# A change to a kernel

A Trainium2 kernel in raw Bass for eight cores. Each change is traced through the code before it is run; then its result is given, and at the end why.

## The inputs

From the reference program:

~~~python
kernel_name = 'mk_audio_tower_d1_tok_audfeat512_r4_d1e34b'
~~~

The reference program's inputs, by name, type and shape, before any split over the cores:

~~~text
x: float32 [32, 256, 23]
L0_tok_W: float32 [128, 115]
L0_tok_b: float32 [128]
L0_tok_gamma: float32 [128]
L0_tok_beta: float32 [128]
L0_attn_W_dq: float32 [128, 64]
L0_attn_W_uq: float32 [64, 128]
L0_attn_W_qr: float32 [64, 16]
L0_attn_W_dkv: float32 [128, 85]
L0_attn_W_ukv: float32 [85, 256]
L0_attn_W_kr: float32 [128, 16]
L0_attn_W_o: float32 [128, 128]
L0_attn_q_ln_g: float32 [64]
L0_attn_q_ln_b: float32 [64]
L0_attn_kv_ln_g: float32 [85]
L0_attn_kv_ln_b: float32 [85]
L0_ffn_gw1: float32 [128, 64]
L0_ffn_gb1: float32 [64]
L0_ffn_gw2: float32 [64, 8]
L0_ffn_gb2: float32 [8]
L0_ffn_we1: float32 [8, 128, 256]
L0_ffn_be1: float32 [8, 256]
L0_ffn_we2: float32 [8, 256, 128]
L0_ffn_be2: float32 [8, 128]
~~~

## The kernel

This version passes the check below. Parts that the changes do not touch are left out, as marked.

~~~python
from contextlib import ExitStack
import numpy as np
import concourse.bass as bass
from concourse import mybir
F32 = mybir.dt.float32
F32R = mybir.dt.float32r
BF16 = mybir.dt.bfloat16
ALU = mybir.AluOpType
ACT = mybir.ActivationFunctionType
AX = mybir.AxisListType
CORES = 8
B_ALL, T_IN, D_IN = 32, 256, 23
B = B_ALL // CORES
CTX = 5
T = T_IN - (CTX - 1)
TILE = T // 2
K_IN = CTX * D_IN
K_PAD = 120
D = 128
N_TOK = B * T
CH = 2 * T
N_CH = N_TOK // CH
CONV_CH = B_ALL * T // CH
CT = CH // TILE
HEADS, DH, R = 8, 16, 2
DQ = DH + R
Q_PROJ, KV_PROJ = D // 2, 2 * D // 3
ROT = HEADS * R
EXPERTS, HID = 8, 256
EPS = 1e-5
SCALE = float(1.0 / np.sqrt(np.float32(DQ)))
STACK = 3 * DQ
SLOT = 64
PROJ_W = 3 * D + 4 * ROT
STAT_W = D + Q_PROJ + KV_PROJ + 1
FRAME_PARTS = (1, 1, 2, 3, 3, 3, 3)
RING = 3
FOLD = 10
W_PIECES = 8
UNITS = N_CH * EXPERTS
LAG = 4
GROUPS = ((0, 1), (1, B))
WARM = (8, 5, 8, 3, 8, 11, 6, 8, 8, 4)
BUSY = {"slots": 1, "stack": 0, "maxima": 2, "masked": 0, "values": 1, "row": 3}
PREPARED = 10
PACK = (("wdq", D, Q_PROJ), ("wdkv", D, KV_PROJ + 1), ("wkr", D, 2 * ROT), ("wo_t", D, D), ("eye", 128, 128),
        ("centre", D, D), ("wq_raw", Q_PROJ, D + 2 * ROT), ("wk_raw", KV_PROJ, 2 * D), ("q_gb", Q_PROJ, 2),
        ("kv_gb", KV_PROJ, 2))
FFN_PACK = (("be1", D, 2 * EXPERTS), ("gw1", D, 64), ("gb1", 64, 1), ("gw2", 65, EXPERTS))
TOKEN_PACK = (("trig", TILE, 2 * 4 * ROT), ("rank", TILE, EXPERTS))
R_EXP, R_DIFF, R_END = 2, 13, 24
def width(pack):
    return sum(cols for _, _, cols in pack)
def columns(tile, pack):
    views, at = {}, 0
    for name, rows, cols in pack:
        views[name] = tile[0:rows, at:at + cols]
        at += cols
    return views
def wait(eng, sem, value):
    if value > 0:
        eng.wait_ge(sem, value)
def build(nc, A, out):
    ctx = ExitStack()
    with ctx:
        def sb(name, shape, dt=F32, where=ctx):
            return where.enter_context(nc.sbuf_tensor(name, shape, dt))
        def sem(name):
            return ctx.enter_context(nc.semaphore(name))
# ... lines 70 to 81 left out
        bn_mv = sb("bn_mv", [D, 2])
        w1_hi = sb("w1_hi", [D, EXPERTS * HID], F32R)
        w1_lo = sb("w1_lo", [D, EXPERTS * HID], F32R)
        w2_hi = sb("w2_hi", [D, EXPERTS * HID], F32R)
        w2_lo = sb("w2_lo", [D, EXPERTS * HID], F32R)
        gw1_hi = sb("gw1_hi", [D, 64], F32R)
        gw1_lo = sb("gw1_lo", [D, 64], F32R)
        half4 = sb("half4", [TILE, CT])
# ... lines 90 to 117 left out
        total = [sb(f"total{i}", [D, CH]) for i in range(N_CH)]
        x_tok = [sb(f"x_tok{i}", [TILE, 2, 2, HEADS, DQ]) for i in range(2)]
        rope = [sb(f"rope{i}", [TILE, 2, 2, 2, ROT]) for i in range(2)]
        stack = [sb(f"stack{i}", [128, 2, 4, T], F32R) for i in range(2)]
        neg_max = [sb(f"neg_max{i}", [TILE, 2, 2, 4]) for i in range(2)]
        neg_max_t = [sb(f"neg_max_t{i}", [HEADS, T], F32R) for i in range(2)]
        sq2 = sb("sq2", [TILE, CT, D])
        wk_g = sb("wk_g", [KV_PROJ, 2 * D])
        with ExitStack() as raw_mem:
            w1_raw = sb("w1_raw", [D, EXPERTS * HID], where=raw_mem)
            w2_raw = sb("w2_raw", [D, EXPERTS * HID], where=raw_mem)
            pick_raw = sb("pick_raw", [2 * EXPERTS, EXPERTS + 1, D], where=raw_mem)
            ones = sb("ones", [128, TILE], where=raw_mem)
            bq_wide = sb("bq_wide", [Q_PROJ, TILE], where=raw_mem)
            yq_t = sb("yq_t", [Q_PROJ, D], where=raw_mem)
            yk_t = sb("yk_t", [KV_PROJ, D], where=raw_mem)
            wq_g = sb("wq_g", [Q_PROJ, D + 2 * ROT], where=raw_mem)
        act_f = [sb(f"act_f{i}", [D, 2, CH]) for i in range(2)]
        act_hi = [sb(f"act_hi{i}", [D, 2, CH], F32R) for i in range(2)]
        act_lo = [sb(f"act_lo{i}", [D, 2, CH], F32R) for i in range(2)]
        with ExitStack() as conv_mem:
            def cb(name, shape, dt=F32):
                return sb(name, shape, dt, conv_mem)
            frames = cb("frames", [K_PAD, B_ALL * T])
            relu_own = cb("relu_own", [D, N_TOK])
            relu_other = [cb(f"relu_other{i}", [D, CH]) for i in range(RING)]
        with ExitStack() as even_mem:
            p0 = [sb("p0_0", [TILE, 4, 2, T], where=even_mem)]
            p1 = [sb("p1_0", [TILE, 4, 2, TILE], where=even_mem)]
        act_f.append(sb("act_f2", [D, 2, CH]))
        act_hi.append(sb("act_hi2", [D, 2, CH], F32R))
        act_lo.append(sb("act_lo2", [D, 2, CH], F32R))
        p0.append(sb("p0_1", [TILE, 4, 2, T]))
        p1.append(sb("p1_1", [TILE, 4, 2, TILE]))
        o_sb = sb("o_sb", [D, 2, T])
        o_rec = sb("o_rec", [TILE, 16, 1])
        o_tok = sb("o_tok", [TILE, 2, D])
        o_feat = sb("o_feat", [D, T])
        with ExitStack() as square_mem:
            squares = sb("squares", [TILE, 2 * B, STAT_W], where=square_mem)
        stack.append(sb("stack2", [128, 2, 4, T], F32R))
        W, F, K = columns(pack, PACK), columns(ffn_pack, FFN_PACK), columns(token_pack, TOKEN_PACK)
        wdq, wdkv, wkr, wo_t, eye, centre = (W[n] for n in ("wdq", "wdkv", "wkr", "wo_t", "eye", "centre"))
        wq_raw, wk_raw, q_gb, kv_gb = (W[n] for n in ("wq_raw", "wk_raw", "q_gb", "kv_gb"))
# ... lines 162 to 166 left out
        ps = ctx.enter_context(nc.psum_tensor("ps", [128, 8, 512], F32))
        def bank(k, rows, cols, at=0):
            return ps[0:rows, k, at:at + cols]
        def spread_bank(n):
            return BC if n < EXPERTS else BC + n % 2
        TR = 0
        Y = (0, 4, 0, 0)
        S, P, M0, M1 = 2, 4, 6, 7
        G = (0, 1)
        BC, UP = 0, 2
        DOWN = (7, 6)
        (s_conv_in, s_pack, s_token, s_masks, s_ffn_in, s_pick, s_raw1, s_raw2, s_pool_c, s_idle, s_rowsum, s_wide, s_prepared, s_prep, s_fold, s_fold_hi,
         s_fold_lo, s_conv, s_relu, s_bn, s_normed, s_normed1, s_hs_hi, s_hs_lo, s_hs_lo1, s_stat, s_square, s_proj,
         s_scaled, s_x, s_pool, s_rope, s_slot_hi, s_slot_lo, s_tr, s_tr_act, s_tr_dve, s_score, s_max, s_mt, s_mt_out,
         s_m_dma0, s_m_dma1, s_st, s_exp, s_masked, s_v, s_pv, s_o_out, s_ot, s_rec, s_o_norm, s_nt, s_nt_out, s_wo,
         s_resid, s_cen, s_sq2, s_chain2, s_var2, s_pow, s_root, s_varis, s_xn, s_xt, s_xh, s_xl, s_gate, s_gh, s_logit, s_router, s_rexp,
         s_ct, s_ct_out, s_bc, s_up, s_gelu, s_high0, s_high1, s_low0, s_low1, s_down, s_weighed, s_total, s_out0, s_out1, s_wsplit,
         s_gsplit, s_picked, s_be2, s_cell) = (sem(n) for n in (
            "s_conv_in s_pack s_token s_masks s_ffn_in s_pick s_raw1 s_raw2 s_pool_c s_idle s_rowsum s_wide s_prepared s_prep s_fold s_fold_hi "
            "s_fold_lo s_conv s_relu s_bn s_normed s_normed1 s_hs_hi s_hs_lo s_hs_lo1 s_stat s_square s_proj "
            "s_scaled s_x s_pool s_rope s_slot_hi s_slot_lo s_tr s_tr_act s_tr_dve s_score s_max s_mt s_mt_out "
            "s_m_dma0 s_m_dma1 s_st s_exp s_masked s_v s_pv s_o_out s_ot s_rec s_o_norm s_nt s_nt_out s_wo "
            "s_resid s_cen s_sq2 s_chain2 s_var2 s_pow s_root s_varis s_xn s_xt s_xh s_xl s_gate s_gh s_logit s_router s_rexp "
            "s_ct s_ct_out s_bc s_up s_gelu s_high0 s_high1 s_low0 s_low1 s_down s_weighed s_total s_out0 s_out1 s_wsplit "
            "s_gsplit s_picked s_be2 s_cell").split())
        s_frames = [sem(f"s_frames{k}") for k in range(len(FRAME_PARTS))]
        s_m_dma, s_out = (s_m_dma0, s_m_dma1), (s_out0, s_out1)
        def relu_out(c):
            return relu_own[:, c * CH:c * CH + CH] if c < N_CH else relu_other[c % RING][:, :]
        def group_tiles(g):
            return slice(2 * GROUPS[g][0], 2 * GROUPS[g][1])
        def group(x, g):
            return x[:, GROUPS[g][0] * T:GROUPS[g][1] * T]
        def chunk(x, c):
            return x[:, c * CH:c * CH + CH]
        block = ctx.enter_context(nc.Block())
        @block.sync
        def _(sp):
            at = 0
            for n, s_part_in in zip(FRAME_PARTS, s_frames):
                cols = slice(at * CH, (at + n) * CH)
                sp.dma_start(frames[:, cols], A["frames"][:, cols]).then_inc(s_part_in, 16)
                at += n
            sp.dma_start(pick_raw[:, :, :], A["pick"]).then_inc(s_pick, 16)
            sp.dma_start(token_pack[:, :], A["token_pack"]).then_inc(s_token, 16)
            sp.dma_start(masks[:, :, :], A["masks"]).then_inc(s_masks, 16)
            sp.dma_start(w1_raw[:, :], A["we1"]).then_inc(s_raw1, 16)
            sp.dma_start(w2_raw[:, :], A["we2"]).then_inc(s_raw2, 16)
            sp.dma_start(ffn_pack[:, :], A["ffn_pack"]).then_inc(s_ffn_in, 16)
            for b in range(B):
                p = b % 2
                sp.wait_ge(s_mt_out, b + 1)
                for half in range(2):
                    row = SLOT * half + STACK
                    sp.dma_start(stack[b % 3][row:row + 1, 0, :, :].bitcast(F32),
                                 neg_max_t[p][4 * half:4 * half + 4, :].bitcast(F32)).then_inc(s_m_dma[p], 16)
            for c in range(N_CH):
                halves = 1 + c // (N_CH - 1)
                for k in range(halves):
                    cols = slice(k * CH // halves, (k + 1) * CH // halves)
                    sp.wait_ge(s_total, 1 + c + k)
                    sp.dma_start(chunk(out, c)[:, cols], total[c][:, cols]).then_inc(s_out[c], 16)
            for c in range(N_CH):
                sp.wait_ge(s_out[c], 16 * (1 + c // (N_CH - 1)))
        @block.gpsimd
        def _(pool):
# ... lines 233 to 249 left out
            def prepare():
                done = 0
                def step(ins):
                    nonlocal done
                    done += 1
                    ins.then_inc(s_prepared, 1)
                    pool.wait_ge(s_prepared, done)
                pool.wait_ge(s_rowsum, 2)
                for w, n, c in ((wdq, Q_PROJ, 11), (wdkv, KV_PROJ, 13)):
                    step(pool.tensor_scalar(vecs[:, c + 1:c + 2], vecs[:, c:c + 1], -1.0 / n, None, ALU.mult))
                    step(pool.tensor_scalar(w[:, 0:n], w[:, 0:n], vecs[:, c + 1:c + 2], None, ALU.add))
                for w, at in ((wq_raw, D), (wkr, 0)):
                    a = w[:, at:at + ROT].rearrange("p (h r) -> p r h", r=R)
                    r = w[:, at + ROT:at + 2 * ROT].rearrange("p (h r) -> p r h", r=R)
                    step(pool.tensor_scalar(r[:, 0], a[:, 1], -1.0, None, ALU.mult))
                    step(pool.tensor_copy(r[:, 1], a[:, 0]))
                step(pool.tensor_scalar(wq_g[:, :], wq_raw, q_gb[:, 0:1], None, ALU.mult))
                step(pool.tensor_scalar(wk_g[:, :], wk_raw, kv_gb[:, 0:1], None, ALU.mult))
                assert done == PREPARED
            prepare()
            def split_weights(k):
                first = k < W_PIECES
                if k % W_PIECES == 0:
                    pool.wait_ge(s_raw1 if first else s_raw2, 16)
                raw, hi, lo = (w1_raw, w1_hi, w1_lo) if first else (w2_raw, w2_hi, w2_lo)
                n = EXPERTS * HID // W_PIECES
                cols = slice(k % W_PIECES * n, k % W_PIECES * n + n)
                pool.tensor_copy(hi[:, cols], raw[:, cols]).then_inc(s_wsplit, 1)
                pool.wait_ge(s_wsplit, 2 * k + 1)
                pool.tensor_tensor(lo[:, cols], raw[:, cols], hi[:, cols].bitcast(F32), ALU.subtract)\
                    .then_inc(s_wsplit, 1)
            def rotate(b):
                q = b % 2
                pool.wait_ge(s_scaled, 2 * b + 2)
                ra = rope[q][:, :, :, :, :].rearrange("p t s a r -> p (t s a r)")
                pool.tensor_tensor(ra, ra, trig, ALU.mult).then_inc(s_pool, 1)
                pool.wait_ge(s_pool, b + 1)
                rr = rope[q][:, :, :, :, :].rearrange("p t s a (h r) -> p (t s) a h r", r=R)
                pool.tensor_tensor(x_tok[q][:, :, :, :, DH:].rearrange("p t s h r -> p (t s) h r"),
                                   rr[:, :, 0], rr[:, :, 1], ALU.add).then_inc(s_rope, 1)
            def causal(b, parts):
                p = b % 2
                for k in parts:
                    units, t = ((2, p1[p][:, :, :, :]), (4, p0[p][:, 0:2, :, 0:TILE]), (6, p0[p][:, 2:4, :, 0:TILE]))[k]
                    wait(pool, s_masked, 3 * b + k)
                    pool.wait_ge(s_exp, 6 * b + units)
                    pool.tensor_tensor(held[:, 0:1], held[:, 1:2], held[:, 1:2], ALU.mult)
                    v = t.rearrange("p a b q -> p (a b) q")
                    pool.affine_select(out=v, in_=v, compare_op=ALU.is_ge, fill=0.0, base=0,
                                       pattern=[[0, v.shape[1]], [1, TILE]], channel_multiplier=-1)\
                        .then_inc(s_masked, 1)
            def gate_power(c):
                pool.wait_ge(s_var2, c + 1)
                pool.tensor_tensor(st2[:, 1, :], st2[:, 3, :], half4[:, :], ALU.pow).then_inc(s_pow, 1)
# ... lines 304 to 312 left out
            split_weights(2)
            pool.wait_ge(s_token, 16)
            rotate(0)
            for k in range(3, 8):
                split_weights(k)
            rotate(1)
            for k in range(8, 11):
                split_weights(k)
            pool.wait_ge(s_ffn_in, 16)
            pool.tensor_copy(gw1_hi[:, :], gw1).then_inc(s_gsplit, 1)
            pool.wait_ge(s_gsplit, 1)
            pool.tensor_tensor(gw1_lo[:, :], gw1, gw1_hi[:, :].bitcast(F32), ALU.subtract).then_inc(s_gsplit, 1)
            pool.wait_ge(s_picked, 1)
            pool.tensor_tensor(be2_lo[:, :], pick_raw[:, EXPERTS, :], pick[:, EXPERTS, :].bitcast(F32), ALU.subtract)\
                .then_inc(s_be2, 1)
            for i in range(1, B):
                if i + 1 < B:
                    rotate(i + 1)
                if i >= 2:
                    causal(i - 2, (2,))
                split_weights(9 + 2 * i)
                if i + 1 < B:
                    split_weights(10 + 2 * i)
                causal(i - 1, (0, 1))
            gate_power(0)
            causal(B - 2, (2,))
            causal(B - 1, (0, 1, 2))
            def low(n):
                p = n % 3
                pool.wait_ge(s_high0, n + 1)
                pool.tensor_tensor(act_lo[p][:, 0, :], act_f[p][:, 0, :], act_hi[p][:, 0, :].bitcast(F32),
                                   ALU.subtract).then_inc(s_low0, 1)
            for n in range(UNITS):
                low(n)
                if n == 1:
                    gate_power(1)
        @block.scalar
        def _(act):
            act.dma_start(conv_in[:, :], A["conv_in"]).then_inc(s_conv_in, 16)
# ... lines 352 to 355 left out
            for c in range(CONV_CH):
                act.wait_ge(s_conv, c + 1)
                if c >= N_CH + RING:
                    act.wait_ge(s_bn, c - RING + 1)
                act.activation(relu_out(c), bank(c % 4, D, CH), ACT.Relu, bias=conv_bias).then_inc(s_relu, 1)
                if c == 4:
                    act.wait_ge(s_pack, 16)
# ... lines 363 to 377 left out
            def square(g):
                act.wait_ge(s_stat, g + 1)
                tiles = group_tiles(g)
                act.activation(squares[:, tiles, :], ps[0:TILE, tiles, 0:STAT_W], ACT.Square).then_inc(s_square, 1)
            def token_root(g):
                act.wait_ge(s_varis, g + 1)
                tiles = group_tiles(g)
                act.activation(sums[:, :, tiles], varis[:, :, tiles], ACT.Sqrt).then_inc(s_root, 1)
# ... lines 386 to 417 left out
            def values_out(b):
                act.wait_ge(s_pv, b + 1)
                wait(act, s_ot, b)
                act.activation(o_sb[:, :, :], bank(M0, D, 2 * T).rearrange("p (a b) -> p a b", a=2), ACT.Identity)\
                    .then_inc(s_o_out, 1)
            def feat_out(b):
                act.wait_ge(s_nt, b + 1)
                wait(act, s_wo, b)
                act.activation(o_feat[:, :], bank(M1, D, T), ACT.Identity).then_inc(s_nt_out, 1)
            def gate_square(c):
                act.wait_ge(s_cen, c + 1)
                act.activation(sq2[:, :, :], bank(G[c], TILE, 4 * D).rearrange("p (a b) -> p a b", a=4), ACT.Square,
                               scale=float(D ** -0.5)).then_inc(s_sq2, 1)
            def gate_high(c):
                act.wait_ge(s_xt, c + 1)
                act.activation(chunk(xh, c), bank(G[c], D, CH), ACT.Identity).then_inc(s_xh, 1)
            def gate_relu(c):
                act.wait_ge(s_gate, c + 1)
                wait(act, s_logit, c)
                act.activation(gh[0:64, :], bank(G[c], 64, CH), ACT.Relu, bias=gb1).then_inc(s_gh, 1)
            def router_exp(c):
                act.wait_ge(s_router, R_END * c + R_EXP)
                act.activation(rt[0][:, :, :], rt[1][:, :, :], ACT.Exp).then_inc(s_rexp, 1)
            def router_tanh(c):
                act.wait_ge(s_router, R_END * c + R_DIFF)
                act.activation(rs[:, 4, :], rs[:, 3, :], ACT.Tanh, scale=0.5).then_inc(s_rexp, 1)
            def combine_out(c):
                act.wait_ge(s_ct, c + 1)
                act.activation(comb_t[c][:, :], bank(G[c], 2 * EXPERTS, CH), ACT.Identity).then_inc(s_ct_out, 1)
# ... lines 447 to 497 left out
            router_exp(0)
            act.activation(warm[:, 0:1], cell[:, 0:1], ACT.Gelu)
            def gelu(n):
                e, p = n % EXPERTS, n % 3
                wait(act, s_low0, n - 2)
                wait(act, s_low1, n - 2)
                for half in range(2):
                    act.wait_ge(s_up, 2 * n + half + 1)
                    act.activation(act_f[p][:, half, :], bank(UP + 2 * (n % 2) + half, D, CH), ACT.Gelu,
                                   bias=be1[:, 2 * e + half:2 * e + half + 1]).then_inc(s_gelu, 1)
            def high(n):
                p = n % 3
                act.wait_ge(s_weighed, n + 1)
                wait(act, s_down, n - 2)
                for half in range(2):
                    act.activation(act_hi[p][:, half, :], act_f[p][:, half, :], ACT.Identity)\
                        .then_inc((s_high0, s_high1)[half], 1)
            gelu(0)
            gelu(1)
            values_out(z)
            router_tanh(0)
            gelu(2)
            combine_out(0)
            feat_out(z)
            high(0)
            high(1)
            gate_square(1)
            for n in range(3, UNITS):
                gelu(n)
                if n == 8:
                    combine_out(1)
                high(n - 1)
                if n == 3:
                    gate_high(1)
                if n == 4:
                    gate_relu(1)
                if n == 5:
                    router_exp(1)
                if n == 7:
                    router_tanh(1)
            high(UNITS - 1)
        @block.vector
        def _(dve):
            V = nc.vector
            count = {}
            def link(ins, s=s_prep):
                count[s] = count.get(s, 0) + 1
                ins.then_inc(s, 1)
                dve.wait_ge(s, count[s])
# ... lines 547 to 611 left out
                def per_token(k, shape):
                    return rstd[:, k, t0:t0 + 2].rearrange("p (t a) -> p t a", a=1).to_broadcast(shape)
# ... lines 614 to 650 left out
            def normalise(b):
                dve.wait_ge(s_ot, b + 1)
                wait(dve, s_nt, b)
                o = bank(M1, TILE, 512).rearrange("p (a c) -> p a c", c=32)
                V.reciprocal(o_rec[:, :, :], o[:, :, DH:DH + 1]).then_inc(s_rec, 1)
                dve.wait_ge(s_rec, b + 1)
                V.tensor_tensor(o_tok[:, :, :].rearrange("p t (a d) -> p (t a) d", d=DH), o[:, :, 0:DH],
                                o_rec[:, :, :].to_broadcast([TILE, 16, DH]), ALU.mult).then_inc(s_o_norm, 1)
            def residual(b):
                dve.wait_ge(s_wo, b + 1)
                hb = h[:, b * T:(b + 1) * T]
                V.scalar_tensor_tensor(hb, bank(M0, D, T), o_bias[:, :], hb, op0=ALU.add, op1=ALU.add)\
                    .then_inc(s_resid, 1)
            def gate_var(c):
                dve.wait_ge(s_sq2, c + 1)
                V.tensor_reduce(st2[:, 0, :], sq2[:, :, :], AX.X, ALU.add).then_inc(s_chain2, 1)
                dve.wait_ge(s_chain2, 4 * c + 1)
                V.tensor_scalar(st2[:, 3, :], st2[:, 0, :], EPS, None, ALU.add).then_inc(s_var2, 1)
            def gate_rstd(c):
                r, w, v = (st2[:, k, :] for k in (1, 2, 3))
                dve.wait_ge(s_pow, c + 1)
                V.tensor_tensor(w, r, r, ALU.mult).then_inc(s_chain2, 1)
                dve.wait_ge(s_chain2, 4 * c + 2)
                V.scalar_tensor_tensor(w, w, -0.5, v, op0=ALU.mult, op1=ALU.mult).then_inc(s_chain2, 1)
                dve.wait_ge(s_chain2, 4 * c + 3)
                V.scalar_tensor_tensor(r, w, 1.5, r, op0=ALU.add, op1=ALU.mult).then_inc(s_chain2, 1)
            def gate_norm(c):
                dve.wait_ge(s_chain2, 4 * c + 4)
                wait(dve, s_xt, c)
                V.tensor_tensor(xn[:, :, :], bank(G[c], TILE, 4 * D).rearrange("p (a b) -> p a b", a=4),
                                st2[:, 1, :].rearrange("p (a b) -> p a b", b=1).to_broadcast([TILE, CT, D]),
                                ALU.mult).then_inc(s_xn, 1)
            def gate_low(c):
                dve.wait_ge(s_xh, c + 1)
                V.tensor_tensor(chunk(xl, c), bank(G[c], D, CH), chunk(xh, c).bitcast(F32), ALU.subtract)\
                    .then_inc(s_xl, 1)
            def router(c, ops):
                shape = [TILE, CT, EXPERTS]
                logits = bank(G[c], TILE, CT * EXPERTS).rearrange("p (t e) -> p t e", e=EXPERTS)
                t = [x[:, :, :] for x in rt]
                r = [rs[:, k, :] for k in range(6)]
                ranks = rank.rearrange("p (a e) -> p a e", a=1).to_broadcast(shape)
                def over(v):
                    return v.rearrange("p (t a) -> p t a", a=1).to_broadcast(shape)
                def first_largest(k, v, top, sel, tmp):
                    if k == 1:
                        return V.tensor_tensor(sel, v, over(top), ALU.is_equal)
                    if k == 2:
                        return V.tensor_tensor(sel, sel, ranks, ALU.mult)
                    if k == 3:
                        return V.tensor_reduce(tmp, sel, AX.X, ALU.max)
                    return V.tensor_tensor(sel, sel, over(tmp), ALU.is_equal)
                for k in ops:
                    if k == 0:
                        dve.wait_ge(s_logit, c + 1)
                        op = V.tensor_reduce(r[0], logits, AX.X, ALU.max)
                    else:
                        dve.wait_ge(s_router, R_END * c + k)
                    if k == 1:
                        op = V.tensor_tensor(t[1], logits, over(r[0]), ALU.subtract)
                    elif k == R_EXP:
                        dve.wait_ge(s_rexp, 2 * c + 1)
                        op = V.tensor_reduce(r[0], t[0], AX.X, ALU.max)
                    elif k == 3:
                        op = V.tensor_reduce(r[2], t[0], AX.X, ALU.add)
                    elif 4 <= k < 8:
                        op = first_largest(k - 3, t[0], r[0], t[3], r[1])
                    elif k == 8:
                        op = V.scalar_tensor_tensor(t[4], t[3], -2.0, t[0], op0=ALU.mult, op1=ALU.add)
                    elif k == 9:
                        op = V.reciprocal(r[5], r[2])
                    elif k == 10:
                        op = V.tensor_reduce(r[2], t[4], AX.X, ALU.max)
                    elif k == 11:
                        op = V.tensor_tensor(r[3], r[2], r[0], ALU.subtract)
                    elif k == R_DIFF - 1:
                        op = V.tensor_tensor(r[3], r[3], r[5], ALU.mult)
                    elif R_DIFF <= k < R_DIFF + 4:
                        op = first_largest(k - R_DIFF + 1, t[4], r[2], t[5], r[1])
                    elif k == 17:
                        dve.wait_ge(s_rexp, 2 * c + 2)
                        op = V.tensor_scalar(r[1], r[4], -0.5, 0.5, ALU.mult, ALU.add)
                    elif k == 18:
                        op = V.tensor_scalar(r[2], r[4], 0.5, 0.5, ALU.mult, ALU.add)
                    elif k == 19:
                        op = V.tensor_tensor(t[0], t[3], over(r[1]), ALU.mult)
                    elif k == 20:
                        op = V.tensor_tensor(t[1], t[5], over(r[2]), ALU.mult)
                    elif k == 21:
                        op = V.tensor_tensor(t[2], t[0], t[1], ALU.add)
                    elif k == 22:
                        wait(dve, s_ct, c)
                        op = V.tensor_copy(cat[:, :, 0:EXPERTS], t[2])
                    elif k == 23:
                        op = V.tensor_tensor(cat[:, :, EXPERTS:], t[2], cat[:, :, 0:EXPERTS].bitcast(F32), ALU.subtract)
                    op.then_inc(s_router, 1)
# ... lines 747 to 797 left out
            router(0, range(R_EXP))
            residual(B - 2)
            def weigh(n):
                p = n % 3
                dve.wait_ge(s_gelu, 2 * n + 2)
                dve.wait_ge(s_bc, n + 1)
                share = bank(spread_bank(n), D, CH).rearrange("p (a b) -> p a b", a=1).to_broadcast([D, 2, CH])
                V.tensor_tensor(act_f[p][:, :, :], act_f[p][:, :, :], share, ALU.mult).then_inc(s_weighed, 1)
            def low(n):
                p = n % 3
                dve.wait_ge(s_high1, n + 1)
                V.tensor_tensor(act_lo[p][:, 1, :], act_f[p][:, 1, :], act_hi[p][:, 1, :].bitcast(F32),
                                ALU.subtract).then_inc(s_low1, 1)
            def finish(c):
                halves = 1 + c // (N_CH - 1)
                dve.wait_ge(s_resid, B)
                dve.wait_ge(s_down, EXPERTS * (c + 1))
                for k in range(halves):
                    cols = slice(k * CH // halves, (k + 1) * CH // halves)
                    V.tensor_tensor(total[c][:, cols], bank(DOWN[c], D, CH)[:, cols], chunk(h, c)[:, cols], ALU.add)\
                        .then_inc(s_total, 1)
            router(0, range(R_EXP, R_END))
            normalise(z)
            weigh(0)
            weigh(1)
            residual(z)
            low(0)
            gate_var(1)
            weigh(2)
            gate_rstd(1)
            low(1)
            gate_norm(1)
            route = {4: range(R_EXP), 5: range(R_EXP, 10), 6: range(10, 17), 7: range(17, R_END)}
            for n in range(3, UNITS):
                weigh(n)
                low(n - 1)
                if n == 3:
                    gate_low(1)
                router(1, route.get(n, ()))
                if n == EXPERTS + 3:
                    finish(0)
            low(UNITS - 1)
            finish(1)
        @block.tensor
        def _(pe):
            mm = nc.tensor.matmul
            def three(dst, w_hi, w_lo, x_hi, x_lo, first=True, last=True):
                mm(dst, w_hi, x_hi, start=first, stop=False)
                mm(dst, w_hi, x_lo, start=False, stop=False)
                return mm(dst, w_lo, x_hi, start=False, stop=last)
# ... lines 848 to 863 left out
            def keep_warm(n, k):
                for _ in range(n):
                    mm(bank(k, 128, 512), idle[:, 0:128], idle[:, :], start=True, stop=True)
# ... lines 867 to 881 left out
            def stat(g):
                pe.wait_ge((s_hs_lo, s_hs_lo1)[g], 1)
                pe.wait_ge(s_fold_lo, 4 if g == 0 else 7)
                tiles = group_tiles(g)
                for j in range(tiles.start, tiles.stop):
                    t = slice(j * TILE, (j + 1) * TILE)
                    last = three(bank(j, TILE, STAT_W), hs_hi[:, t], hs_lo[:, t], stat_hi[:, :], stat_lo[:, :])
                last.then_inc(s_stat, 1)
# ... lines 890 to 963 left out
            def values(b):
                q = b % 2
                wait(pe, s_resid, b)
                if b == 0:
                    pe.wait_ge(s_fold_lo, 8)
                keep_warm(BUSY["masked"], M0)
                pe.wait_ge(s_masked, 3 * b + 3)
                pe.wait_ge(s_v, b + 1)
                o = bank(M0, D, 2 * T).rearrange("p (g t) -> p g t", g=2)
                for g in range(2):
                    for j in range(4):
                        mm(o[32 * j:32 * j + 32, g], v_ones[b][:, 0, 4 * g + j, :], p0[q][:, j, g, :],
                           start=g == 0, stop=False, skip_group_check=True)
                    for j in range(4):
                        last = mm(o[32 * j:32 * j + 32, g, TILE:], v_ones[b][:, 1, 4 * g + j, :],
                                  p1[q][:, j, g, :], start=False, stop=True, skip_group_check=True)
                last.then_inc(s_pv, 1)
            def values_t(b):
                wait(pe, s_nt_out, b)
                keep_warm(BUSY["values"], M1)
                pe.wait_ge(s_o_out, b + 1)
                for t in range(2):
                    for g in range(2):
                        last = nc.tensor.transpose(bank(M1, TILE, D, (2 * t + g) * D),
                                                   o_sb[:, g, t * TILE:t * TILE + TILE], eye)
                last.then_inc(s_ot, 1)
            def normed_t(b):
                pe.wait_ge(s_o_norm, b + 1)
                for t in range(2):
                    last = nc.tensor.transpose(bank(M1, D, TILE, t * TILE), o_tok[:, t, :], eye[0:TILE, 0:TILE])
                last.then_inc(s_nt, 1)
            def output(b):
                pe.wait_ge(s_nt_out, b + 1)
                mm(bank(M0, D, T), wo_t, o_feat[:, :], start=True, stop=True).then_inc(s_wo, 1)
            def gate_centre(c):
                pe.wait_ge(s_resid, 2 * c + 2)
                if c == 0:
                    pe.wait_ge(s_tr_act, 2 * B)
                    pe.wait_ge(s_tr_dve, 2 * B)
                for j in range(CT):
                    t = slice(c * CH + j * TILE, c * CH + (j + 1) * TILE)
                    last = mm(bank(G[c], TILE, D, j * D), h[:, t], centre, start=True, stop=True)
                last.then_inc(s_cen, 1)
            def gate_t(c):
                pe.wait_ge(s_xn, c + 1)
                for j in range(CT):
                    last = nc.tensor.transpose(bank(G[c], D, TILE, j * TILE), xn[:, j, :], eye[0:TILE, 0:TILE])
                last.then_inc(s_xt, 1)
            def gate(c):
                pe.wait_ge(s_xl, c + 1)
                if c == 0:
                    pe.wait_ge(s_gsplit, 2)
                three(bank(G[c], 64, CH), gw1_hi[:, :], gw1_lo[:, :], chunk(xh, c), chunk(xl, c)).then_inc(s_gate, 1)
            def logits(c):
                pe.wait_ge(s_gh, c + 1)
                for j in range(CT):
                    last = mm(bank(G[c], TILE, EXPERTS, EXPERTS * j), gh[:, j * TILE:j * TILE + TILE], gw2,
                              start=True, stop=True)
                last.then_inc(s_logit, 1)
            def combine_t(c):
                pe.wait_ge(s_router, R_END * (c + 1))
                for j in range(CT):
                    last = mm(bank(G[c], 2 * EXPERTS, TILE, j * TILE), cat[:, j, :], eye_r[:, :], start=True, stop=True)
                last.then_inc(s_ct, 1)
            def up(n):
                c, e = divmod(n, EXPERTS)
                if n < 2:
                    pe.wait_ge(*((s_mt_out, B), (s_exp, 6 * B))[n])
                    pe.wait_ge(s_wsplit, 4 * W_PIECES)
                for half in range(2):
                    wait(pe, s_gelu, 2 * (n - 2) + half + 1)
                    cols = slice(e * HID + half * D, e * HID + half * D + D)
                    three(bank(UP + 2 * (n % 2) + half, D, CH), w1_hi[:, cols], w1_lo[:, cols],
                          chunk(xh, c), chunk(xl, c)).then_inc(s_up, 1)
            def spread(n):
                c, e = divmod(n, EXPERTS)
                pe.wait_ge(s_ct_out, c + 1)
                if n == 0:
                    pe.wait_ge(s_picked, 1)
                wait(pe, s_weighed, n if n <= EXPERTS else n - 1)
                mm(bank(spread_bank(n), D, CH), pick[:, e, :], comb_t[c][:, :], start=True, stop=True).then_inc(s_bc, 1)
            def bias(c):
                pe.wait_ge(s_be2, 1)
                pe.wait_ge(s_ct_out, c + 1)
                pe.wait_ge(*((s_nt_out, B), (s_resid, B))[c])
                mm(bank(DOWN[c], D, CH), pick[:, EXPERTS, :], comb_t[c][:, :], start=True, stop=False)
                mm(bank(DOWN[c], D, CH), be2_lo[:, :], comb_t[c][:, :], start=False, stop=False)
            def down(n):
                c, e = divmod(n, EXPERTS)
                for half in range(2):
                    pe.wait_ge((s_low0, s_low1)[half], n + 1)
                    cols = slice(e * HID + half * D, e * HID + half * D + D)
                    last = three(bank(DOWN[c], D, CH), w2_hi[:, cols], w2_lo[:, cols],
                                 act_hi[n % 3][:, half, :], act_lo[n % 3][:, half, :],
                                 False, e == EXPERTS - 1 and half == 1)
                last.then_inc(s_down, 1)
            pe.wait_ge(s_relu, CONV_CH)
            stat(0)
# ... lines 1062 to 1144 left out
            normed_t(z - 1)
            up(0)
            output(z - 1)
            up(1)
            values(z)
            up(2)
            values_t(z)
            up(3)
            combine_t(0)
            spread(0)
            normed_t(z)
            spread(1)
            output(z)
            spread(2)
            for n in range(UNITS):
                if n + LAG < UNITS:
                    up(n + LAG)
                if n == 0:
                    gate_centre(1)
                if n == 1:
                    gate_t(1)
                if n == 2:
                    gate(1)
                if n == 5:
                    combine_t(1)
                if n % EXPERTS == 0:
                    bias(n // EXPERTS)
                down(n)
                if n + 3 < UNITS:
                    spread(n + 3)
                if n == 2:
                    logits(1)
def packed(pack, arrays):
    rows = max(r for _, r, _ in pack)
    rows = 128 if rows > TILE else rows
    return np.concatenate([np.pad(arrays[n], ((0, rows - arrays[n].shape[0]), (0, cols - arrays[n].shape[1])))
                           for n, _, cols in pack], 1)
def kernel(**inputs):
# ... lines 1183 to 1224 left out
    aps = {n[3:-5]: nc.dram_tensor(n, v.shape, mybir.dt.from_np(v.dtype), kind="ExternalInput").ap()
           for n, v in per_core[0].items()}
    out = nc.dram_tensor("out_dram", (D, N_TOK), F32, kind="ExternalOutput").ap()
# ... lines 1228 to 1231 left out
~~~

## The check

Each version is built for the chip and then run in the instruction-level simulator with its race detector on. The run must end, and the outputs must be finite and agree with the reference within bounds. A version can fail by a data race, a semaphore race, a deadlock, NaN or inf, wrong values, a read of memory that it has not written, or a refusal by the build. The simulator fills memory that was never written with NaN and refuses most reads of bytes that still belong to an earlier tile. The race detector takes semaphore waits and drains, with what follows from them, as order. Queue order serves between TensorE's matmuls and transposes, except in the row-tile case below; on another engine it does not order a compute instruction's write after an earlier compute instruction's read, whatever the distance. It also counts as data races, when nothing orders them, two engines on one PSUM bank and 32-partition quadrant, reads included; two matmuls from different row tiles of one tiling mode into one bank and quadrant; and two Pool instructions in which different Q7 cores both read or both write the same 16 partitions, the cores being counted from each operand's start partition. A wait on an engine's compute instruction covers its earlier compute instructions. Most reads of SBUF or PSUM bytes last written under another tensor's name are refused, padding included.

## Change 1, to the kernel above

~~~diff
--- before.py
+++ after.py
@@ -38,7 +38,7 @@
 FOLD = 10
 W_PIECES = 8
 UNITS = N_CH * EXPERTS
-LAG = 4
+ACTS = 8
 GROUPS = ((0, 1), (1, B))
 WARM = (8, 5, 8, 3, 8, 11, 6, 8, 8, 4)
 BUSY = {"slots": 1, "stack": 0, "maxima": 2, "masked": 0, "values": 1, "row": 3}
@@ -82,8 +82,7 @@
         bn_mv = sb("bn_mv", [D, 2])
         w1_hi = sb("w1_hi", [D, EXPERTS * HID], F32R)
         w1_lo = sb("w1_lo", [D, EXPERTS * HID], F32R)
-        w2_hi = sb("w2_hi", [D, EXPERTS * HID], F32R)
-        w2_lo = sb("w2_lo", [D, EXPERTS * HID], F32R)
+        w2 = sb("w2", [D, EXPERTS * HID])
         gw1_hi = sb("gw1_hi", [D, 64], F32R)
         gw1_lo = sb("gw1_lo", [D, 64], F32R)
         half4 = sb("half4", [TILE, CT])
@@ -118,44 +117,38 @@
         total = [sb(f"total{i}", [D, CH]) for i in range(N_CH)]
         x_tok = [sb(f"x_tok{i}", [TILE, 2, 2, HEADS, DQ]) for i in range(2)]
         rope = [sb(f"rope{i}", [TILE, 2, 2, 2, ROT]) for i in range(2)]
-        stack = [sb(f"stack{i}", [128, 2, 4, T], F32R) for i in range(2)]
+        stack = [sb(f"stack{i}", [128, 2, 4, T], F32R) for i in range(3)]
         neg_max = [sb(f"neg_max{i}", [TILE, 2, 2, 4]) for i in range(2)]
         neg_max_t = [sb(f"neg_max_t{i}", [HEADS, T], F32R) for i in range(2)]
         sq2 = sb("sq2", [TILE, CT, D])
         wk_g = sb("wk_g", [KV_PROJ, 2 * D])
         with ExitStack() as raw_mem:
             w1_raw = sb("w1_raw", [D, EXPERTS * HID], where=raw_mem)
-            w2_raw = sb("w2_raw", [D, EXPERTS * HID], where=raw_mem)
             pick_raw = sb("pick_raw", [2 * EXPERTS, EXPERTS + 1, D], where=raw_mem)
             ones = sb("ones", [128, TILE], where=raw_mem)
             bq_wide = sb("bq_wide", [Q_PROJ, TILE], where=raw_mem)
             yq_t = sb("yq_t", [Q_PROJ, D], where=raw_mem)
             yk_t = sb("yk_t", [KV_PROJ, D], where=raw_mem)
             wq_g = sb("wq_g", [Q_PROJ, D + 2 * ROT], where=raw_mem)
-        act_f = [sb(f"act_f{i}", [D, 2, CH]) for i in range(2)]
-        act_hi = [sb(f"act_hi{i}", [D, 2, CH], F32R) for i in range(2)]
-        act_lo = [sb(f"act_lo{i}", [D, 2, CH], F32R) for i in range(2)]
+        act_f = [sb(f"act_f{i}", [D, 2, CH]) for i in range(4)]
         with ExitStack() as conv_mem:
             def cb(name, shape, dt=F32):
                 return sb(name, shape, dt, conv_mem)
             frames = cb("frames", [K_PAD, B_ALL * T])
             relu_own = cb("relu_own", [D, N_TOK])
             relu_other = [cb(f"relu_other{i}", [D, CH]) for i in range(RING)]
+        with ExitStack() as square_mem:
+            squares = sb("squares", [TILE, 2 * B, STAT_W], where=square_mem)
         with ExitStack() as even_mem:
             p0 = [sb("p0_0", [TILE, 4, 2, T], where=even_mem)]
             p1 = [sb("p1_0", [TILE, 4, 2, TILE], where=even_mem)]
-        act_f.append(sb("act_f2", [D, 2, CH]))
-        act_hi.append(sb("act_hi2", [D, 2, CH], F32R))
-        act_lo.append(sb("act_lo2", [D, 2, CH], F32R))
+        act_f += [sb(f"act_f{i}", [D, 2, CH]) for i in range(4, ACTS)]
         p0.append(sb("p0_1", [TILE, 4, 2, T]))
         p1.append(sb("p1_1", [TILE, 4, 2, TILE]))
         o_sb = sb("o_sb", [D, 2, T])
         o_rec = sb("o_rec", [TILE, 16, 1])
         o_tok = sb("o_tok", [TILE, 2, D])
         o_feat = sb("o_feat", [D, T])
-        with ExitStack() as square_mem:
-            squares = sb("squares", [TILE, 2 * B, STAT_W], where=square_mem)
-        stack.append(sb("stack2", [128, 2, 4, T], F32R))
         W, F, K = columns(pack, PACK), columns(ffn_pack, FFN_PACK), columns(token_pack, TOKEN_PACK)
         wdq, wdkv, wkr, wo_t, eye, centre = (W[n] for n in ("wdq", "wdkv", "wkr", "wo_t", "eye", "centre"))
         wq_raw, wk_raw, q_gb, kv_gb = (W[n] for n in ("wq_raw", "wk_raw", "q_gb", "kv_gb"))
@@ -168,7 +161,7 @@
         def bank(k, rows, cols, at=0):
             return ps[0:rows, k, at:at + cols]
         def spread_bank(n):
-            return BC if n < EXPERTS else BC + n % 2
+            return BC + (n % 2 if n > EXPERTS else 0)
         TR = 0
         Y = (0, 4, 0, 0)
         S, P, M0, M1 = 2, 4, 6, 7
@@ -180,14 +173,14 @@
          s_scaled, s_x, s_pool, s_rope, s_slot_hi, s_slot_lo, s_tr, s_tr_act, s_tr_dve, s_score, s_max, s_mt, s_mt_out,
          s_m_dma0, s_m_dma1, s_st, s_exp, s_masked, s_v, s_pv, s_o_out, s_ot, s_rec, s_o_norm, s_nt, s_nt_out, s_wo,
          s_resid, s_cen, s_sq2, s_chain2, s_var2, s_pow, s_root, s_varis, s_xn, s_xt, s_xh, s_xl, s_gate, s_gh, s_logit, s_router, s_rexp,
-         s_ct, s_ct_out, s_bc, s_up, s_gelu, s_high0, s_high1, s_low0, s_low1, s_down, s_weighed, s_total, s_out0, s_out1, s_wsplit,
+         s_ct, s_ct_out, s_bc, s_up, s_gelu, s_down, s_weighed, s_total, s_out0, s_out1, s_wsplit,
          s_gsplit, s_picked, s_be2, s_cell) = (sem(n) for n in (
             "s_conv_in s_pack s_token s_masks s_ffn_in s_pick s_raw1 s_raw2 s_pool_c s_idle s_rowsum s_wide s_prepared s_prep s_fold s_fold_hi "
             "s_fold_lo s_conv s_relu s_bn s_normed s_normed1 s_hs_hi s_hs_lo s_hs_lo1 s_stat s_square s_proj "
             "s_scaled s_x s_pool s_rope s_slot_hi s_slot_lo s_tr s_tr_act s_tr_dve s_score s_max s_mt s_mt_out "
             "s_m_dma0 s_m_dma1 s_st s_exp s_masked s_v s_pv s_o_out s_ot s_rec s_o_norm s_nt s_nt_out s_wo "
             "s_resid s_cen s_sq2 s_chain2 s_var2 s_pow s_root s_varis s_xn s_xt s_xh s_xl s_gate s_gh s_logit s_router s_rexp "
-            "s_ct s_ct_out s_bc s_up s_gelu s_high0 s_high1 s_low0 s_low1 s_down s_weighed s_total s_out0 s_out1 s_wsplit "
+            "s_ct s_ct_out s_bc s_up s_gelu s_down s_weighed s_total s_out0 s_out1 s_wsplit "
             "s_gsplit s_picked s_be2 s_cell").split())
         s_frames = [sem(f"s_frames{k}") for k in range(len(FRAME_PARTS))]
         s_m_dma, s_out = (s_m_dma0, s_m_dma1), (s_out0, s_out1)
@@ -211,7 +204,7 @@
             sp.dma_start(token_pack[:, :], A["token_pack"]).then_inc(s_token, 16)
             sp.dma_start(masks[:, :, :], A["masks"]).then_inc(s_masks, 16)
             sp.dma_start(w1_raw[:, :], A["we1"]).then_inc(s_raw1, 16)
-            sp.dma_start(w2_raw[:, :], A["we2"]).then_inc(s_raw2, 16)
+            sp.dma_start(w2[:, :], A["we2"]).then_inc(s_raw2, 16)
             sp.dma_start(ffn_pack[:, :], A["ffn_pack"]).then_inc(s_ffn_in, 16)
             for b in range(B):
                 p = b % 2
@@ -268,15 +261,13 @@
                 assert done == PREPARED
             prepare()
             def split_weights(k):
-                first = k < W_PIECES
-                if k % W_PIECES == 0:
-                    pool.wait_ge(s_raw1 if first else s_raw2, 16)
-                raw, hi, lo = (w1_raw, w1_hi, w1_lo) if first else (w2_raw, w2_hi, w2_lo)
+                if k == 0:
+                    pool.wait_ge(s_raw1, 16)
                 n = EXPERTS * HID // W_PIECES
-                cols = slice(k % W_PIECES * n, k % W_PIECES * n + n)
-                pool.tensor_copy(hi[:, cols], raw[:, cols]).then_inc(s_wsplit, 1)
+                cols = slice(k * n, k * n + n)
+                pool.tensor_copy(w1_hi[:, cols], w1_raw[:, cols]).then_inc(s_wsplit, 1)
                 pool.wait_ge(s_wsplit, 2 * k + 1)
-                pool.tensor_tensor(lo[:, cols], raw[:, cols], hi[:, cols].bitcast(F32), ALU.subtract)\
+                pool.tensor_tensor(w1_lo[:, cols], w1_raw[:, cols], w1_hi[:, cols].bitcast(F32), ALU.subtract)\
                     .then_inc(s_wsplit, 1)
             def rotate(b):
                 q = b % 2
@@ -313,10 +304,10 @@
             split_weights(2)
             pool.wait_ge(s_token, 16)
             rotate(0)
-            for k in range(3, 8):
+            for k in range(3, 6):
                 split_weights(k)
             rotate(1)
-            for k in range(8, 11):
+            for k in range(6, W_PIECES):
                 split_weights(k)
             pool.wait_ge(s_ffn_in, 16)
             pool.tensor_copy(gw1_hi[:, :], gw1).then_inc(s_gsplit, 1)
@@ -330,22 +321,11 @@
                     rotate(i + 1)
                 if i >= 2:
                     causal(i - 2, (2,))
-                split_weights(9 + 2 * i)
-                if i + 1 < B:
-                    split_weights(10 + 2 * i)
                 causal(i - 1, (0, 1))
             gate_power(0)
             causal(B - 2, (2,))
             causal(B - 1, (0, 1, 2))
-            def low(n):
-                p = n % 3
-                pool.wait_ge(s_high0, n + 1)
-                pool.tensor_tensor(act_lo[p][:, 0, :], act_f[p][:, 0, :], act_hi[p][:, 0, :].bitcast(F32),
-                                   ALU.subtract).then_inc(s_low0, 1)
-            for n in range(UNITS):
-                low(n)
-                if n == 1:
-                    gate_power(1)
+            gate_power(1)
         @block.scalar
         def _(act):
             act.dma_start(conv_in[:, :], A["conv_in"]).then_inc(s_conv_in, 16)
@@ -498,44 +478,34 @@
             router_exp(0)
             act.activation(warm[:, 0:1], cell[:, 0:1], ACT.Gelu)
             def gelu(n):
-                e, p = n % EXPERTS, n % 3
-                wait(act, s_low0, n - 2)
-                wait(act, s_low1, n - 2)
+                e, p = n % EXPERTS, n % ACTS
+                wait(act, s_down, n - ACTS + 1)
                 for half in range(2):
                     act.wait_ge(s_up, 2 * n + half + 1)
                     act.activation(act_f[p][:, half, :], bank(UP + 2 * (n % 2) + half, D, CH), ACT.Gelu,
                                    bias=be1[:, 2 * e + half:2 * e + half + 1]).then_inc(s_gelu, 1)
-            def high(n):
-                p = n % 3
-                act.wait_ge(s_weighed, n + 1)
-                wait(act, s_down, n - 2)
-                for half in range(2):
-                    act.activation(act_hi[p][:, half, :], act_f[p][:, half, :], ACT.Identity)\
-                        .then_inc((s_high0, s_high1)[half], 1)
             gelu(0)
+            values_out(z)
             gelu(1)
-            values_out(z)
+            feat_out(z)
+            gelu(2)
             router_tanh(0)
-            gelu(2)
+            gate_square(1)
+            gelu(3)
             combine_out(0)
-            feat_out(z)
-            high(0)
-            high(1)
-            gate_square(1)
-            for n in range(3, UNITS):
+            gelu(4)
+            gate_high(1)
+            gelu(5)
+            gelu(6)
+            gate_relu(1)
+            gelu(7)
+            router_exp(1)
+            for n in range(8, UNITS):
                 gelu(n)
                 if n == 8:
+                    router_tanh(1)
+                if n == 10:
                     combine_out(1)
-                high(n - 1)
-                if n == 3:
-                    gate_high(1)
-                if n == 4:
-                    gate_relu(1)
-                if n == 5:
-                    router_exp(1)
-                if n == 7:
-                    router_tanh(1)
-            high(UNITS - 1)
         @block.vector
         def _(dve):
             V = nc.vector
@@ -798,16 +768,11 @@
             router(0, range(R_EXP))
             residual(B - 2)
             def weigh(n):
-                p = n % 3
+                p = n % ACTS
                 dve.wait_ge(s_gelu, 2 * n + 2)
                 dve.wait_ge(s_bc, n + 1)
                 share = bank(spread_bank(n), D, CH).rearrange("p (a b) -> p a b", a=1).to_broadcast([D, 2, CH])
                 V.tensor_tensor(act_f[p][:, :, :], act_f[p][:, :, :], share, ALU.mult).then_inc(s_weighed, 1)
-            def low(n):
-                p = n % 3
-                dve.wait_ge(s_high1, n + 1)
-                V.tensor_tensor(act_lo[p][:, 1, :], act_f[p][:, 1, :], act_hi[p][:, 1, :].bitcast(F32),
-                                ALU.subtract).then_inc(s_low1, 1)
             def finish(c):
                 halves = 1 + c // (N_CH - 1)
                 dve.wait_ge(s_resid, B)
@@ -816,27 +781,26 @@
                     cols = slice(k * CH // halves, (k + 1) * CH // halves)
                     V.tensor_tensor(total[c][:, cols], bank(DOWN[c], D, CH)[:, cols], chunk(h, c)[:, cols], ALU.add)\
                         .then_inc(s_total, 1)
-            router(0, range(R_EXP, R_END))
+            router(0, range(R_EXP, R_DIFF))
             normalise(z)
+            router(0, range(R_DIFF, R_END))
+            residual(z)
+            gate_var(1)
             weigh(0)
+            gate_rstd(1)
+            gate_norm(1)
             weigh(1)
-            residual(z)
-            low(0)
-            gate_var(1)
+            gate_low(1)
             weigh(2)
-            gate_rstd(1)
-            low(1)
-            gate_norm(1)
-            route = {4: range(R_EXP), 5: range(R_EXP, 10), 6: range(10, 17), 7: range(17, R_END)}
-            for n in range(3, UNITS):
+            router(1, range(R_EXP))
+            weigh(3)
+            router(1, range(R_EXP, R_DIFF))
+            weigh(4)
+            router(1, range(R_DIFF, R_END))
+            for n in range(5, UNITS):
                 weigh(n)
-                low(n - 1)
-                if n == 3:
-                    gate_low(1)
-                router(1, route.get(n, ()))
-                if n == EXPERTS + 3:
+                if n == EXPERTS + 2:
                     finish(0)
-            low(UNITS - 1)
             finish(1)
         @block.tensor
         def _(pe):
@@ -1029,7 +993,7 @@
                 c, e = divmod(n, EXPERTS)
                 if n < 2:
                     pe.wait_ge(*((s_mt_out, B), (s_exp, 6 * B))[n])
-                    pe.wait_ge(s_wsplit, 4 * W_PIECES)
+                    pe.wait_ge(s_wsplit, 2 * W_PIECES)
                 for half in range(2):
                     wait(pe, s_gelu, 2 * (n - 2) + half + 1)
                     cols = slice(e * HID + half * D, e * HID + half * D + D)
@@ -1040,7 +1004,7 @@
                 pe.wait_ge(s_ct_out, c + 1)
                 if n == 0:
                     pe.wait_ge(s_picked, 1)
-                wait(pe, s_weighed, n if n <= EXPERTS else n - 1)
+                wait(pe, s_weighed, n - 1 if n > EXPERTS else n)
                 mm(bank(spread_bank(n), D, CH), pick[:, e, :], comb_t[c][:, :], start=True, stop=True).then_inc(s_bc, 1)
             def bias(c):
                 pe.wait_ge(s_be2, 1)
@@ -1050,12 +1014,12 @@
                 mm(bank(DOWN[c], D, CH), be2_lo[:, :], comb_t[c][:, :], start=False, stop=False)
             def down(n):
                 c, e = divmod(n, EXPERTS)
+                pe.wait_ge(s_raw2, 16)
+                pe.wait_ge(s_weighed, n + 1)
                 for half in range(2):
-                    pe.wait_ge((s_low0, s_low1)[half], n + 1)
                     cols = slice(e * HID + half * D, e * HID + half * D + D)
-                    last = three(bank(DOWN[c], D, CH), w2_hi[:, cols], w2_lo[:, cols],
-                                 act_hi[n % 3][:, half, :], act_lo[n % 3][:, half, :],
-                                 False, e == EXPERTS - 1 and half == 1)
+                    last = mm(bank(DOWN[c], D, CH), w2[:, cols], act_f[n % ACTS][:, half, :], start=False,
+                              stop=e == EXPERTS - 1 and half == 1)
                 last.then_inc(s_down, 1)
             pe.wait_ge(s_relu, CONV_CH)
             stat(0)
@@ -1145,35 +1109,37 @@
             normed_t(z - 1)
             up(0)
             output(z - 1)
+            values(z)
             up(1)
-            values(z)
+            values_t(z)
             up(2)
-            values_t(z)
+            normed_t(z)
             up(3)
+            output(z)
+            up(4)
+            gate_centre(1)
             combine_t(0)
+            up(5)
             spread(0)
-            normed_t(z)
+            bias(0)
+            gate_t(1)
+            up(6)
+            down(0)
             spread(1)
-            output(z)
-            spread(2)
-            for n in range(UNITS):
-                if n + LAG < UNITS:
-                    up(n + LAG)
-                if n == 0:
-                    gate_centre(1)
-                if n == 1:
-                    gate_t(1)
-                if n == 2:
-                    gate(1)
-                if n == 5:
+            gate(1)
+            up(7)
+            logits(1)
+            for n in range(1, UNITS):
+                if n == 4:
                     combine_t(1)
-                if n % EXPERTS == 0:
-                    bias(n // EXPERTS)
+                if n < EXPERTS:
+                    up(n + EXPERTS - 1)
+                if n + 1 < UNITS and n != 1:
+                    spread(n)
+                if n == EXPERTS:
+                    up(UNITS - 1)
+                    bias(1)
                 down(n)
-                if n + 3 < UNITS:
-                    spread(n + 3)
-                if n == 2:
-                    logits(1)
 def packed(pack, arrays):
     rows = max(r for _, r, _ in pack)
     rows = 128 if rows > TILE else rows
~~~

### Trace

Step 1. The hunks, in order.
- Constants: `LAG` is removed and `ACTS = 8` is added.
- SBUF: `w2_hi`/`w2_lo` become one F32 `w2`, loaded directly. `w2_raw` goes. The third `stack` moves early. `act_hi`/`act_lo` go. `act_f` grows to 8, as 4 + 4. `squares` moves in front of `even_mem`.
- `spread_bank` is rewritten. `s_high0/1` and `s_low0/1` are removed.
- Pool: `split_weights` covers w1 only (k 0..7). `low` is removed. `gate_power(1)` moves.
- ACT: `gelu` waits on `s_down`. `high` is removed. The tail is re-ordered.
- DVE: slots are modulo 8. `low` is removed. The router for chunk 1 is interleaved with `weigh(2..4)`.
- PE: `up` waits for 16 on `s_wsplit`. `down` uses fp32 operands. The tail and its loop are rewritten.

Step 2. Space. CH = 504, so one `act_f` is 2·504·4 = 4032 B. In the overlay the old peak was 6·4032 + conv 42336 = 66528 B. The new one is 4·4032 + 42336 = 58464 B. The even branch is 16128 + 16128 + 12096 + 4112 = 48464 B, below that. `stack2` adds 8064 B outside the overlay, while w2 drops from 16384 to 8192 B. The total falls by 8192 B, so it fits.

Step 3. Do the new overlays collide? The raw tiles are 8192 + 4608 + 504 + 504 + 512 + 512 + 640 = 15472 B, under the 16128 B of `act_f0..3`, so the frames do not touch them. `gelu(0)` overwrites `w1_raw`, and `up(0)` waits `s_wsplit` for 2·8 = 16, which all Pool splits give. `act_f2/3` cover `pick_raw`, whose Pool read `be2_lo` precedes every `causal`. `values(z)` waits `s_masked` before `up(1)` and `up(2)`, so `gelu(2)` is behind it. `act_f4..6` cover `p0_0`/`p1_0`, last read by `values(2)`, which precedes `values(z)` and therefore `up(4)`. No collision is found among the printed lines.

Step 4. Are the operands of `down` legal and written? `w2` and `act_f` are both F32, the output is a 504-column fp32 row in one bank, and `pe.wait_ge(s_raw2, 16)` covers the load. `bias(c)` opens bank 7 or 6 with `start=True`, and `down` adds with `start=False`. Slot n % 8 is rewritten by `gelu(n)` only after `s_down >= n-7`, which is `down(n-8)` complete. This is sound.

Step 5. Banks. UP uses 2..5, DOWN uses 7 and 6, spreads use bank 0 through n = 8, then 1 for odd n. `combine_out` must precede any spread of its chunk by `pe.wait_ge(s_ct_out, c + 1)`. `bias(0)` waits `s_nt_out` 4 before using M1 = 7. No clash shows here.

Step 6. Does the early tail make progress? `gelu(0)`, `values_out(z)` and `gelu(1)` match PE `up(0)`, `values(z)`, `up(1)`. `normed_t(z)` needs `normalise(z)`, which follows router ops 2..12, and these need `router_exp(0)`. `output(z)` gives `residual(z)`, whose `s_resid` 4 frees `gate_centre(1)`. `up(4)` needs `gelu(2)`, which ACT runs before `gate_square(1)`. `combine_t(0)` needs `s_router` 24, whose op 17 needs `router_tanh(0)`, and that comes after `gelu(2)`. `spread(0)` frees `weigh(0)`, then `gate_rstd(1)` and `gate_norm(1)` with Pool's `gate_power(1)`. `gate_t(1)`, `down(0)`, `spread(1)` and `weigh(1)` follow. Then `gate_low(1)` and `gate(1)` run, `up(7)` has `gelu(5)`, and `gate_relu(1)` frees `logits(1)`. All of that closes.

Step 7. The PE loop by hand. The spread line is `if n + 1 < UNITS and n != 1: spread(n)`.
- n = 1: `up(8)`, no spread, `down(1)` on `s_weighed` 2, already given by `weigh(1)`.
- n = 2: `up(9)` after `gelu(7)`, `spread(2)` makes `s_bc` 3, `down(2)`.
- n = 3: `up(10)` after `gelu(8)`, `spread(3)` makes `s_bc` 4, `down(3)`. `gelu(8)` is behind `router_exp(1)`, which needs `s_router` 26 from the two ops after `weigh(2)`, so it runs.
- n = 4: `combine_t(1)` comes first, then `up(11)`, then `spread(4)`.

Step 8. Can `combine_t(1)` start at n = 4? It waits `s_router >= R_END * 2` = 48. The DVE order is `weigh(3)`, `router(1, range(R_EXP, R_DIFF))`, `weigh(4)`, `router(1, range(R_DIFF, R_END))`. After op 12 the count is 24 + 13 = 37. `weigh(4)` then waits `dve.wait_ge(s_bc, n + 1)`, that is 5. At that point spreads 0, 1, 2 and 3 have run, so `s_bc` is 4. The fifth increment belongs to `spread(4)`, behind `combine_t(1)` on PE's own stream, whose wait is still blocked. The remaining 11 router increments are behind `weigh(4)` on DVE. PE waits for DVE at 48 and DVE waits for PE at 5.

Step 9. Could another engine break the cycle? `s_bc` is incremented only in `spread`, and `s_router` only in `router`. ACT's `router_tanh(1)` needs 37 and can run, but it raises only `s_rexp`. Nothing releases either side.

Step 10. The end of the loop. n = 15 fails `n + 1 < UNITS`, so `spread(15)` is never issued. There are 15 spreads (0, 1, 2..14), while `weigh(15)` needs `s_bc` 16 and `down(15)` needs `s_weighed` 16. That is a second stop, independent of the first.

Step 11. Remaining places. `sq2` is rewritten by `gate_square(1)` only after `s_cen` 2, which follows `residual(z)` and so `gate_var(0)`. `gh` is guarded by `wait(act, s_logit, c)`, and `xn` by `wait(dve, s_xt, c)`. Some bodies are left out (exp, score, token_sums among them) and are not judged. Neither stop depends on them.

Step 12. Weighing. No race or refusal was found ahead of the stop. The cycle at n = 4 holds on every schedule and comes first, and the missing `spread(15)` would stop the run in any case. The forecast is a deadlock.

Verdict before the run: it deadlocks (chance of passing: 2 in 100).

### Result

The version deadlocked.

~~~text
DeadlockException: Deadlock detected!
simulate(): machine quiescent with 31 timeline(s) still parked — deadlock:
  core 0 I-1817: parked on SemWait { wait: SyncWait { sync_type: semaphore, id: 170, ant_name: Some("s_router"), wait_mode: sem_ge_imm, wait_value: Some(48), wait_reg: None }, receive_overhead_ns: 29 }
  core 0 I-1961: parked on SemWait { wait: SyncWait { sync_type: semaphore, id: 96, ant_name: Some("barrier_Pool_Activation_PE_DVE_SP_gather"), wait_mode: sem_ge_imm, wait_value: Some(4), wait_reg: None }, receive_overhead_ns: 8 }
  core 0 I-499: parked on SemWait { wait: SyncWait { sync_type: semaphore, id: 172, ant_name: Some("s_ct"), wait_mode: sem_ge_imm, wait_value: Some(2), wait_reg: None }, receive_overhead_ns: 8 }
[cut]
~~~

## Trying a fix

Step 8 found it: the message's `s_router` wait for 48 is `combine_t(1)` at n = 4, ahead of the only remaining source of `s_bc` 5. The spread line of step 7 must run one unit ahead, which also issues the `spread(15)` missed in step 10.

~~~diff
--- before.py
+++ after.py
@@ -1135,6 +1135,6 @@
                 if n < EXPERTS:
                     up(n + EXPERTS - 1)
-                if n + 1 < UNITS and n != 1:
-                    spread(n)
+                if n + 1 < UNITS:
+                    spread(n + 1)
                 if n == EXPERTS:
                     up(UNITS - 1)
~~~

`spread(4)` now runs at n = 3, so `weigh(4)` and the last router operations precede `combine_t(1)`. The loop issues spreads 2 to 15, 16 with the earlier two. Each waits for weights that `down(n)` needs anyway; `spread(8)` at n = 7 has `combine_out(1)` behind `gelu(10)`, fed at n = 3. Bank reuse keeps its `s_weighed` guards. The remaining risk is a race hidden by the stop. Chance of passing: 85 in 100.

The patched version passed the check.

The pass confirms that the patched loop ends without a race and with right values; it was not run on a chip. The patch cures the fault: it adds no wait and gives up no part of the change. Moving `combine_t(1)` to n = 5 would, by the code, open the cycle alone but still leave `spread(15)` out; that was not run. The forecast's risk was a race hidden by the stop, and no race appeared.

## Why change 1 failed

By the code, an in-order stream cannot pass its own blocked wait, and here each stream needed what lay behind the other's. Before the change, `spread(n + 3)` ran ahead of `combine_t(1)`: `spread(7)`, the last that the router operations stood behind, was issued at n = 4. The Trainium skill's page on debugging hangs lists an unsatisfiable set of semaphore waits as a cause of kernel hangs, so a chip would hang too (not run).

The trace in hindsight. The forecast was right, and step 8 decided it. Step 11's order of `gate_var(0)` rests on left-out lines, as does the value of `z` in steps 3 and 6. The first run confirms the first stop. It does not reach step 10's second one, which was not run by itself. The code supports it, and the patched version lacks it, since `spread(n + 1)` at n = 14 issues `spread(15)`. The pass also upholds the space and overlay findings of steps 2 and 3 for the simulator, as the repair leaves those lines alone.

To carry over. When a software pipeline is re-phased across engines, count at each blocking wait how many producer steps the waiting engine has already issued, against what the other engine needs before it can raise the awaited count. Count the producer calls to the last trip as well.
